# A change to a kernel

A Trainium2 kernel in Tile. Each change is traced through the code before it is run; then its result is given, and at the end why.

## The inputs

The reference program's inputs, by name, type and shape:

~~~text
r_user_embedding: float32 [1024, 128]
r_item_historical_embedding: float32 [1024, 100, 128]
r_item_embedding: float32 [1024, 128]
r_mask: int32 [1024, 100]
r_sequential_length: int32 [1024]
L0_rec_gru_Wih: float32 [384, 128]
L0_rec_gru_Whh: float32 [384, 128]
L0_rec_gru_bih: float32 [384]
L0_rec_gru_bhh: float32 [384]
L0_rec_att_W0: float32 [80, 512]
L0_rec_att_b0: float32 [80]
L0_rec_att_W1: float32 [40, 80]
L0_rec_att_b1: float32 [40]
L0_rec_att_W2: float32 [1, 40]
L0_rec_att_b2: float32 [1]
L0_rec_aug_Wr: float32 [128, 256]
L0_rec_aug_br: float32 [128]
L0_rec_aug_Wu: float32 [128, 256]
L0_rec_aug_bu: float32 [128]
L0_rec_aug_Wh: float32 [128, 256]
L0_rec_aug_bh: float32 [128]
L0_rec_ph_W0: float32 [200, 640]
L0_rec_ph_b0: float32 [200]
L0_rec_ph_W1: float32 [80, 200]
L0_rec_ph_b1: float32 [80]
L0_rec_ph_W2: float32 [1, 80]
L0_rec_ph_b2: float32 [1]
~~~

## The kernel

This version passes the check below. Parts that the changes do not touch are left out, as marked.

~~~python
from contextlib import ExitStack
import concourse.bass as bass
import concourse.tile as tile
from concourse import mybir
from concourse.bass import ts
from concourse.masks import make_identity
from concourse._compat import with_exitstack
F32 = mybir.dt.float32
BF16 = mybir.dt.bfloat16
I32 = mybir.dt.int32
U8 = mybir.dt.uint8
AF = mybir.ActivationFunctionType
ALU = mybir.AluOpType
AX = mybir.AxisListType
PSUM = bass.MemoryType.PSUM
DRAM = bass.MemoryType.DRAM
P = 128
B = 1024
T = 100
HB = 512
NH = B // HB
NG = B // P
GH = HB // P
R = 32
KH = HB // R
NK = B // R
A0, A1 = 80, 40
M0, M1 = 200, 80
MC = 100
QA, QB = (2, 3), (3, 2)
# ... lines 31 to 34 left out
SC = tuple(R * b + A1 - R for b in QB)
# ... lines 36 to 39 left out
ENDS = (*range(8, 81, 8), 86, 90, 93, 96, 98, T)
G = 4
WHOLE = 1
READ = [G] * WHOLE + [2 * G] * ((T - WHOLE * G) // (2 * G))
READ += [T - sum(READ)] * (sum(READ) < T)
FIRST = [sum(READ[:q]) for q in range(len(READ))]
AHEAD = 2
GATHER = 70
EIGHTH, LEAST = 8, R
ONE = 72
LINES = (((0, 2, 38), (16, 8, 41)), ((0, 40, 41),))
ROOM = [
# ... lines 52 to 54 left out
ALIVE = [[min(HB, 2 * -(-r // (2 * EIGHTH))) for r in room] for room in ROOM] + [[HB] * T]
WIDTHS = [[max(LEAST, n) for n in alive] for alive in ALIVE]
FREE_BANK, EARLY_BANKS, LATE_BANKS = 6, (2, 5, 6, 0), (3, 4, 1)
PR = P // NH
BQ = B // (P // R)
HALF_TIME = T // 2
@with_exitstack
def kernel_body(ctx: ExitStack, tc: tile.TileContext, a: dict, out: bass.AP):
    nc = tc.nc
    const = ctx.enter_context(tc.tile_pool(name="const", bufs=1))
    dram = ctx.enter_context(tc.tile_pool(name="dram", bufs=1, space=DRAM))
    keys_d = [
        dram.tile([B, n * P] if q < WHOLE else [NK * P, n * R], F32, name=f"keys_d{q}")
        for q, n in enumerate(READ)
    ]
    mask_d = dram.tile([T, B], BF16, name="mask_d")
    inv_d = dram.tile([B, 2], I32, name="inv_d")
    over_d = dram.tile([1, 1], I32, name="over_d")
    att_d = [dram.tile([T, HB], F32, name=f"att_d{i}") for i in range(NH)]
    pooled_d = [
        dram.tile([B, n], F32, name=f"pooled_d{j}") for j, n in enumerate((R, P - R))
    ]
    rlen_d = dram.tile([NG, P], F32, name="rlen_d")
    part_d = dram.tile([B, M0], F32, name="part_d")
    early_d = dram.tile([B, 1], F32, name="early_d")
    def load(name, shape, src=None, dt=F32):
        t = const.tile(shape, dt, name=name)
        nc.sync.dma_start(out=t, in_=a[name] if src is None else src)
        return t
    ident = const.tile([P, P], F32, name="ident")
    item = const.tile([P, B], F32, name="item")
    hist = const.tile([P, B], F32, name="hist")
    pooled = const.tile([P, NK, R], F32, name="pooled")
    idx = const.tile([P, GH, NH * 2], I32, name="idx")
    idx_k = const.tile([P, KH, NH], I32, name="idx_k")
    idx_p = const.tile([P, HB // PR], I32, name="idx_p")
    h_all = const.tile([P, NH, HB], F32, name="h_all")
    h3 = [h_all[:, i, :] for i in range(NH)]
    mid = ctx.enter_context(tc.tile_pool(name="mid", bufs=2))
    kx = ctx.enter_context(tc.tile_pool(name="kx", bufs=NH))
    later = {}
    def gather(dst, src, g, i):
        nc.gpsimd.indirect_dma_start(
            out=dst,
            out_offset=None,
            in_=src,
            in_offset=bass.IndirectOffsetOnAxis(ap=idx[:, g, 2 * i : 2 * i + 1], axis=0),
        )
    rows = {}
    def load_rows(q, i, width, tiles):
        n = READ[q]
        if q < WHOLE:
            r = rows[q, i] = tiles.tile([P, GH, n * P], F32, tag="once", name="rows")
# ... lines 108 to 112 left out
        some = [
            tiles.tile([P, KH // parts, n * R], F32, tag=tag, name="rows") for _ in range(parts)
        ]
        rows[q, i] = some
# ... lines 117 to 119 left out
    def load_row(q, i, k):
        some = rows[q, i]
        part, at = divmod(k, KH // len(some))
        r = some[part]
        if later.get("pace") is not None:
            nc.gpsimd.tensor_copy(r[:, at, 0:1], later["pace"])
        nc.gpsimd.indirect_dma_start(
            out=r[:, at, :],
            out_offset=None,
            in_=keys_d[q],
            in_offset=bass.IndirectOffsetOnAxis(ap=idx_k[:, k, i : i + 1], axis=0),
        )
    def all_of(steps):
        for _ in steps:
            pass
    def gru_phase(pools):
        wih = const.tile([P, 3, P], F32, name="wih")
        nc.sync.dma_start(out=wih, in_=a["wih"])
        xp = pools.enter_context(tc.tile_pool(name="xp", bufs=8))
        x_first = xp.tile([P, HB], F32, name="x")
# ... lines 140 to 142 left out
        x_second = xp.tile([P, HB], F32, name="x")
# ... lines 144 to 146 left out
        pre = pools.enter_context(tc.tile_pool(name="pre", bufs=1))
        brz = const.tile([P, 2], F32, name="brz")
        nc.gpsimd.memset(hist, 0.0)
        table = pre.tile([P, 1], F32, name="table")
        nc.scalar.activation(table, hist[:, 0:1], AF.Sigmoid)
        wk, wkq, wq, w12, bm = [], [], [], [], []
        for i in range(NH):
            for l, n in ((wk, "wk"), (wkq, "wkq"), (wq, "wq"), (w12, "w12_")):
                l.append(const.tile([P, P], F32, name=f"{n}{i}"))
                nc.gpsimd.memset(l[i], 0.0)
            bm.append(const.tile([P, 1], F32, name=f"bm{i}"))
            nc.gpsimd.memset(bm[i], 0.0)
        s_bs = []
        for j in range(2 * NH):
            s_bs.append(const.tile([P, HB], F32, name=f"s_b{j}"))
            nc.gpsimd.memset(s_bs[j], 0.0)
        q0 = pre.tile([P, B], F32, name="q0")
        hp = pools.enter_context(tc.tile_pool(name="hp", bufs=5))
        wp = pools.enter_context(tc.tile_pool(name="wp", bufs=2))
        sp = pools.enter_context(tc.tile_pool(name="sp", bufs=2))
        kp = pools.enter_context(tc.tile_pool(name="kp", bufs=3 * NH))
        ps = pools.enter_context(tc.tile_pool(name="ps", bufs=6, space=PSUM))
        pa = pools.enter_context(tc.tile_pool(name="pa", bufs=2, space=PSUM))
        idle = wp.tile([P, HB], F32, tag="kq", name="idle", bufs=2 * NH)
        nc.vector.memset(idle, 0.0)
        for _ in range(2):
            p = pa.tile([P, HB], F32, tag="a", name="pd")
# ... lines 174 to 193 left out
        def item_part():
            for i in range(NH):
                pq = ps.tile([P, HB], F32, tag="g", name="pq")
                nc.tensor.matmul(
                    pq, lhsT=wq[i], rhs=item[:, ts(i, HB)], start=True, stop=True
                )
                nc.scalar.activation(q0[:, ts(i, HB)], pq, AF.Identity, bias=bm[i])
        def load_later():
            once = dict(tag="once")
            mask_ti = mid.tile([T, B], I32, name="mask_ti", **once)
# ... lines 204 to 208 left out
            mask_tb = mid.tile([T, B], BF16, name="mask_tb", **once)
# ... lines 210 to 212 left out
            on = pre.tile([P, NK, T], U8, name="on")
            later["on"] = on
            for i in reversed(range(NH)):
                mask_i = mid.tile([P, KH, T], I32, name="mask_i", **once)
# ... lines 217 to 225 left out
            len_i = pre.tile([P, NG], I32, name="len_i")
            nc.sync.dma_start(out=len_i, in_=a["len_i"].rearrange("(g p) -> p g", p=P))
            step_i = pre.tile([P, T], I32, name="step_i")
            nc.gpsimd.iota(step_i, pattern=[[1, T]], base=0, channel_multiplier=0)
            ids = pre.tile([P, NG, 2], I32, name="ids")
            nc.gpsimd.iota(ids[:, :, 0], pattern=[[P, NG]], base=0, channel_multiplier=1)
            rooms = []
            for j, lines in enumerate(LINES):
                rooms.append(pre.tile([1, T], I32, name=f"room_i{j}"))
# ... lines 235 to 243 left out
            length = pre.tile([P, NG], F32, name="length")
            nc.scalar.copy(length, len_i)
            step = pre.tile([P, T], F32, name="step")
            nc.scalar.copy(step, step_i)
            own = pre.tile([P, NG], F32, name="own")
            nc.scalar.copy(own, ids[:, :, 0])
            room = []
            for j, room_i in enumerate(rooms):
                room.append(pre.tile([1, T], F32, name=f"room{j}"))
                nc.scalar.copy(room[-1], room_i)
            yield
            alive = mid.tile([P, NG, T], F32, name="alive", **once)
# ... lines 256 to 261 left out
            ones = pre.tile([P, 1], F32, name="ones")
            nc.gpsimd.memset(ones, 1.0)
            rlen = pre.tile([P, NG], F32, name="rlen")
            nc.vector.reciprocal(rlen, length)
            nc.sync.dma_start(out=rlen_d.rearrange("g p -> p g"), in_=rlen)
            len_r = mid.tile([P, B], I32, name="len_r", **once)
            nc.sync.dma_start(out=len_r, in_=a["len_i"].partition_broadcast(P))
            yield
            count = ps.tile([1, T], F32, tag="g", name="count")
# ... lines 271 to 274 left out
            over = pre.tile([1, len(LINES)], F32, name="over")
# ... lines 276 to 286 left out
            over_i = pre.tile([1, 1], I32, name="over_i")
# ... lines 288 to 290 left out
            order = mid.tile([P, B], F32, name="order", **once)
            nc.scalar.copy(order, len_r)
            yield
            row = mid.tile([P, B], F32, name="row", **once)
# ... lines 295 to 306 left out
            r3 = pre.tile([P, 1], F32, name="r3")
            quarter = pre.tile([P, 1], F32, name="quarter")
# ... lines 309 to 317 left out
            place = pre.tile([P, NG], F32, name="place")
# ... lines 319 to 326 left out
            rank = pre.tile([P, NG], F32, name="rank")
            rank_i = pre.tile([P, NG], I32, name="rank_i")
            for g in range(NG):
                above = mid.tile([P, B], F32, name="above", **once)
# ... lines 331 to 358 left out
            place_i = pre.tile([P, KH, NH, 2], I32, name="place_i")
            len_k = pre.tile([P, NK], I32, name="len_k")
# ... lines 361 to 371 left out
            last = pre.tile([P, NK], F32, name="last")
            nc.scalar.copy(last, len_k)
            column = pre.tile([P, R], F32, name="column")
            nc.vector.tensor_scalar(column, step[:, :R], quarter, None, ALU.add)
            yield
            used = pre.tile([P, NK, R], U8, name="used")
# ... lines 378 to 402 left out
        class Half:
            def __init__(self, i):
                self.i = i
                self.cols = ts(i, HB)
                self.ks = ts(i, KH)
                self.h = {}
                self.mv = self.copy = None
                self.first = {}
                self.todo = []
                self.x = {0: x_second if i else x_first}
                self.m = {}
                self.kt = {}
                self.s_bs = s_bs[i::NH]
            def load(self, t, again=False):
                if t or again:
                    x = xp.tile([P, HB], F32, name="x")
                    nc.sync.dma_start(out=x, in_=a["hist_x"][t][:, self.cols])
                    self.x[t] = x
            def load_mask(self, t):
                m = xp.tile([P, HB], BF16, name="m")
                nc.sync.dma_start(
                    out=m, in_=mask_d[t, self.cols].partition_broadcast(P)
                )
                self.m[t] = m
            def history(self, t):
                acc = hist[:, self.cols]
                x, m = self.x[t], self.m.pop(t)
                d = wp.tile([P, HB], F32, tag="kw", name="xm")
                nc.gpsimd.tensor_mul(d, x, m)
                nc.gpsimd.tensor_add(acc, acc, d)
            def gru(self, t, after_gate, after_sum):
                x = self.x[t]
                h = self.h[t - 1] if t else hist[:, self.cols]
                hn = hp.tile([P, HB], F32, tag="h", name="hn")
                self.h[t] = hn
                def gate(g, parts):
                    p = ps.tile([P, HB], F32, tag="g", name=f"ps{g}")
                    for j, (w, v) in enumerate(parts):
                        for q in range(P // R):
                            nc.tensor.matmul(
                                p[ts(q, R), :],
                                lhsT=w[:, g, ts(q, R)],
                                rhs=v,
                                start=(j == 0),
                                stop=(j == len(parts) - 1),
                            )
                    return p
                both = ((wih, x), (whh, h)) if t else ((wih, x),)
                pr = gate(0, both)
                r = wp.tile([P, HB], F32, tag="r", name="r")
                nc.scalar.activation(r, pr, AF.Sigmoid, bias=brz[:, 0:1])
# ... lines 454 to 456 left out
                pi = gate(2, ((wih, x),))
                pz = gate(1, both)
                u = wp.tile([P, HB], F32, tag="u", name="u")
                if t:
                    nc.vector.scalar_tensor_tensor(
# ... lines 462 to 464 left out
                        in1=r,
                        op0=ALU.add,
                        op1=ALU.mult,
                    )
# ... lines 469 to 474 left out
                d = wp.tile([P, HB], F32, tag="d", name="d")
                nc.vector.tensor_sub(d, h, pi)
                nc.vector.tensor_mul(d, pz, d)
                nc.vector.tensor_add(pi, pi, d)
                self.copy = hn, pi
                if t == T - 1 and self.i:
                    self.keep()
                kq = wp.tile([P, HB], F32, tag="kq", name="kq", bufs=2 * NH)
                nc.vector.tensor_mul(kq, pi, item[:, self.cols])
                self.first[t] = hn, kq
            def keep(self):
                if self.copy is not None:
                    nc.scalar.copy(*self.copy)
                    self.copy = None
            def transpose(self, t):
                q, n = divmod(t, G)
                h = self.h.pop(t) if t < T - 1 else self.h[t]
                if n == 0:
                    self.kt[q] = (kx if q % 4 == 1 else kp).tile(
                        [P, KH, G, R], F32, tag="kt", name="kt"
                    )
                kt = self.kt[q]
                nc.vector.transpose(kt[:, :, n, :], h.rearrange("p (k r) -> p k r", r=R))
                if q < WHOLE:
                    to = keys_d[q][self.cols, :].rearrange(
                        "(k r) (n a c) -> n a r k c", r=R, n=G, c=R
                    )
                    for p in range(P // R):
                        nc.sync.dma_start(
                            out=to[n, p], in_=kt[p * R : (p + 1) * R, :, n, :]
                        )
                elif n == G - 1 and t < T - 1:
                    self.store(q)
            def store(self, q):
                row, part = divmod(q - WHOLE, 2)
                nc.sync.dma_start(
                    out=keys_d[WHOLE + row].rearrange("(k p) m -> p k m", p=P)[
                        :, self.ks, ts(part, G * R)
                    ],
                    in_=self.kt[q].rearrange("p k n c -> p k (n c)"),
                )
            def pool(self, count, eng):
                while count and self.todo:
                    e, n, t = self.todo.pop(0)
                    count -= t is not None
                    acc = pooled[:, self.ks, :]
                    psum = eng is nc.vector and e[1] is not None
                    w = e[psum][:, self.ks, n].unsqueeze(2).to_broadcast(acc.shape)
                    if t is None:
                        eng.tensor_mul(acc, acc, w)
                        continue
                    k = self.kt[t // G][:, :, t % G, :]
                    if t == 0:
                        eng.tensor_mul(acc, k, w)
                    else:
                        if psum:
                            d = blocked(banks["kw"])
                        else:
                            d = wp.tile([P, KH, R], F32, tag="kw", name="kw")
                        eng.tensor_mul(d, k, w)
                        eng.tensor_add(acc, acc, d)
                    if t is not None and t % G == G - 1:
                        del self.kt[t // G]
            def load_features(self):
                self.rlen = xp.tile([P, HB], F32, tag="x", name="rlen")
                nc.sync.dma_start(
                    out=self.rlen,
                    in_=rlen_d.rearrange("g p -> (g p)")[self.cols].partition_broadcast(P),
                )
                self.user = xp.tile([P, HB], F32, tag="x", name="user")
                nc.sync.dma_start(out=self.user, in_=a["user"][:, self.cols])
            def cross_features(self):
                acc = hist[:, self.cols]
                nc.gpsimd.tensor_mul(acc, acc, self.rlen)
                self.cross = xp.tile([P, HB], F32, tag="x", name="cross")
                nc.gpsimd.tensor_mul(self.cross, item[:, self.cols], acc)
            def features(self, g):
                if g == 0:
                    self.part = kp.tile([P, GH, M0], F32, tag="kt", name="part")
                b = slice(self.i * HB + g * P, self.i * HB + (g + 1) * P)
                comb = (
                    self.user[:, ts(g, P)], item[:, b], hist[:, b], self.cross[:, ts(g, P)]
                )
                p = banks["f"][g % 2][:, :M0]
                for c, v in enumerate(comb):
                    nc.tensor.matmul(
# ... lines 561 to 566 left out
                yield
                nc.scalar.copy(self.part[:, g, :], p)
                if g == GH - 1:
                    nc.sync.dma_start(
                        out=part_d[self.cols, :].rearrange("(g p) f -> p g f", p=P),
                        in_=self.part,
                    )
                yield
        def blocked(t):
            return t.rearrange("p (k r) -> p k r", r=R)
        halves = [Half(i) for i in range(NH)]
        left = {}
        banks = {}
        def attend(t):
            p = left[t] = [pa.tile([P, HB], F32, tag="a", name="pm") for _ in halves]
            old = [half.mv if t else hist[:, half.cols] for half in halves]
            k_rows = slice(0 if t <= T else 2 * R, P)
            def pack(i, q, w, v, start, stop):
                s = ts(q, R)
                nc.tensor.matmul(p[i][s, :], lhsT=w[:, s], rhs=v, start=start, stop=stop)
            def first(i, q, j):
                if t < T:
                    w = (wk, wkq)[j][i]
                    pack(i, q, w, halves[i].first[t][j], j == 0 and q != QB[i], j == 1)
            def more(i, q):
                pack(i, q, w12[i][k_rows, :], old[i][k_rows, :], True, q == QA[i] or t >= T)
            for turn in range(2 * NH):
                i, j = divmod(turn, 2)
                for q in range(2):
                    first(i, q, j)
                if i == 0:
                    for q in range(2, P // R):
                        more((QA, QB)[j].index(q), q)
                else:
                    for q in range(2, P // R):
                        first(QB.index(q), q, j)
        blocks = [0, *ENDS]
        soft = {"stages": [], "exp": None, "j": 0}
        def take(t):
            if t < 0:
                return
            p = left.pop(t)
            rows = slice(0 if t < T else 2 * R, P)
            sums = []
            for half in halves:
                if t < T:
                    sums.append(wp.tile([P, HB], F32, name="f"))
                    nc.vector.tensor_add(sums[-1], p[half.i], q0[:, half.cols])
            for half in halves:
                half.mv = wp.tile([P, HB], F32, name="mv", bufs=4)
                to, of, bias = half.mv[rows, :], p[half.i][rows, :], bm[half.i][rows, :]
                if t < T:
                    nc.scalar.activation(to, sums[half.i], AF.Relu)
                else:
                    nc.scalar.activation(to, of, AF.Relu, bias=bias)
            s, j = t - 2, soft["j"]
            if s < 0:
                return
            for half in halves:
                nc.sync.dma_start(
                    out=s_bs[NH * (j % 2) + half.i].rearrange("(p r) f -> p r f", r=R)[
                        :, s - blocks[j], :
                    ],
                    in_=half.mv[SC[half.i] : SC[half.i] + 1, :]
                    .unsqueeze(1)
                    .to_broadcast([1, P // R, HB]),
                )
            if s == blocks[j + 1] - 1:
                softmax()
        def softmax():
            j = soft["j"]
            b0, b1 = blocks[j], blocks[j + 1]
            n, last = b1 - b0, b1 == T
            rows = n + (1 if j else 0)
            on = later["on"][:, :, b0:b1]
            top_old, den_old = soft.get("top"), soft.get("den")
            e = sp.tile([P, NK, 2 * G + 1], F32, name="e", bufs=3)
            both = e, None
            if banks:
                b = banks["e"].pop()
                both = e, b[:, : NK * (G + 1)].rearrange("p (k n) -> p k n", n=G + 1)
                e = both[1]
                top_n, den_n = (b[:, NK * m : NK * (m + 1)] for m in range(G + 1, G + 3))
            top = sp.tile([P, NK], F32, name="top", bufs=3)
            den = sp.tile([P, NK], F32, name="den", bufs=3)
            if both[1] is None:
                top_n, den_n = top, den
            soft.update(j=j + 1, top=top, den=den, e=both)
            def scores(i):
                ks = ts(i, KH)
                if banks:
                    pt = blocked(banks["pt"])
                else:
                    pt = pa.tile([P, KH, R], F32, tag="a", name="pt")
                nc.vector.transpose(
                    pt, s_bs[NH * (j % 2) + i].rearrange("p (k r) -> p k r", r=R)
                )
                nc.vector.tensor_mul(e[:, ks, :n], pt[:, :, :n], on[:, ks, :])
            def tops():
                scores(1)
                nc.vector.tensor_reduce(top_n, e[:, :, :n], AX.X, ALU.max)
                if j:
                    nc.vector.tensor_max(top, top_n, top_old)
                    nc.vector.tensor_sub(e[:, :, n], top_old, top_n)
                    if both[1] is not None:
                        nc.vector.tensor_scalar_min(e[:, :, n], e[:, :, n], 0.0)
                nc.vector.tensor_sub(
                    e[:, :, :n], e[:, :, :n], top.unsqueeze(2).to_broadcast([P, NK, n])
                )
                soft["exp"] = exponents
            def exponents():
                nc.scalar.activation(e[:, :, :rows], e[:, :, :rows], AF.Exp)
            def sums():
                nc.vector.tensor_mul(e[:, :, :n], e[:, :, :n], on)
                nc.vector.tensor_reduce(den_n, e[:, :, :n], AX.X, ALU.add)
                if j:
                    old = sp.tile([P, NK], F32, name="old")
                    nc.vector.tensor_mul(old, den_old, e[:, :, n])
                    nc.vector.tensor_add(den, den_n, old)
                if last:
                    nc.vector.reciprocal(den, den)
                    nc.vector.tensor_mul(
                        e[:, :, :rows],
                        e[:, :, :rows],
                        den.unsqueeze(2).to_broadcast([P, NK, rows]),
                    )
                if both[1] is not None:
                    nc.vector.tensor_copy(both[0][:, :, :rows], e[:, :, :rows])
                for half in halves:
                    if j:
                        half.todo.append((both, n, None))
                    half.todo += [(both, t - b0, t) for t in range(b0, b1)]
            soft["stages"] += [lambda: scores(0), tops, sums]
        def stage(count=1):
            for _ in range(count):
                if soft["stages"]:
                    soft["stages"].pop(0)()
        def exponents():
            if soft["exp"] is not None:
                soft["exp"]()
                soft["exp"] = None
        def nothing():
            pass
        rest = load_later()
        early = [load_rows(0, i, HB, mid) for i in range(NH)]
        more_early = load_rows(1, 0, HB, kx)
        def gather_early(n):
            for _ in range(n):
                next(more_early)
        late, again, early_from = 6, 24, 84
        for s in range(T):
# ... lines 718 to 721 left out
            def loads():
                for half in halves:
                    for m in range(1, AHEAD + 1) if s == 0 else (AHEAD,):
                        if s + m < T:
                            half.load(s + m)
                            if s + m >= late:
                                half.load_mask(s + m)
                    if s == T - AHEAD:
                        half.load_features()
                if more_history and due == 0:
                    halves[i].load(n, again=True)
                    halves[i].load_mask(n)
            def after_gate():
                halves[1].keep()
                if s:
                    take(s - 2)
                loads()
            staged = None
            for half in halves:
                half.gru(
                    s,
                    after_gate if half.i == 0 else halves[0].keep,
                    (lambda: half.transpose(s - 1)) if s else nothing,
                )
                if half.i == 0:
                    staged = bool(soft["stages"])
                    stage(0 if last else 1)
            exponents()
            if s == 0:
                attention_weights()
# ... lines 752 to 757 left out
            for n_x in range(s + (s > early_from), min(s + (s >= early_from), T - 1) + 1):
                for half in halves:
                    if n_x >= late:
                        half.history(n_x)
            for half in halves:
                if last:
                    half.cross_features()
            if s == T - 2:
                gather_early(4)
            for half in halves:
                half.pool(2 if len(half.todo) > 7 or s >= 92 else 1, nc.gpsimd)
                if s >= GATHER:
                    next(early[half.i], None)
            if more_history and due == 2:
                halves[i].history(n)
        all_of(rest)
        b = [ps.tile([P, HB], F32, tag="g", name="last") for _ in range(6)]
        banks.update(e=[b[0], b[5]], kw=b[4], pt=b[3], f=[b[1], b[2]])
        features = [half.features(g) for half in halves for g in range(GH)]
        def some(*these):
            for f in these:
                next(features[f])
        gather_early(4)
        some(0, 1)
        take(T - 2)
        attend(T - 1)
        stage(2)
        weights = soft["e"][0]
        exponents()
        some(0, 1)
        some(2, 3)
        take(T - 1)
        some(2, 3)
        attend(T)
        some(4)
        for half in halves:
            half.transpose(T - 1)
        stage()
        n = ENDS[-3] - ENDS[-4] + 1
        copy = banks["e"][0][:, : NK * n].rearrange("p (k n) -> p k n", n=n)
        nc.vector.tensor_copy(copy, weights[:, :, :n])
        for half in halves:
            half.todo = [
                ((w[0], copy if w[0] is weights else None), n, t) for w, n, t in half.todo
            ]
        halves[0].pool(T, nc.gpsimd)
        halves[1].pool(1, nc.vector)
        stage()
        take(T)
        some(4)
        attend(T + 1)
        some(5, 6)
        stage()
        take(T + 1)
        exponents()
        some(5, 6)
        some(7)
        for half in halves:
            half.store((T - 1) // G)
        halves[1].pool(T, nc.vector)
        stage()
        gather_early(3)
        halves[0].pool(T, nc.gpsimd)
        some(7)
        stage(2)
        exponents()
        stage()
        halves[0].pool(T, nc.gpsimd)
        halves[1].pool(T, nc.vector)
        gather_early(3)
        for half in reversed(halves):
            t = blocked(s_bs[NH * (soft["j"] % 2) + half.i])
            nc.vector.tensor_mul(t, later["used"][:, half.ks, :], pooled[:, half.ks, :])
            first, others = (
                d[half.cols, :].rearrange("(k r) (p c) -> p r k c", r=R, c=R) for d in pooled_d
            )
            nc.sync.dma_start(out=first[0], in_=t[:R])
            later["att", half.i] = [
                (others[p - 1], t[p * R : (p + 1) * R]) for p in range(1, P // R)
            ]
        for to, t in later["att", 1]:
            nc.sync.dma_start(out=to, in_=t)
    def augru_phase(pools, widths, alive):
        qp = pools.enter_context(tc.tile_pool(name="qp3", bufs=4 * NH))
        fp = pools.enter_context(tc.tile_pool(name="fp3", bufs=NH))
        wp = pools.enter_context(tc.tile_pool(name="wp3", bufs=3))
        sp = pools.enter_context(tc.tile_pool(name="sp3", bufs=2))
        kp = pools.enter_context(tc.tile_pool(name="kp3", bufs=4))
        minus = [wp.tile([P, P], F32, name=f"minus{j}", bufs=1) for j in range(2)]
        one = min((t for t in range(T) if widths[t] <= ONE), default=T)
        sums = {}
        ps = [
            pools.enter_context(tc.tile_pool(name=f"ps3_{n}", bufs=1, space=PSUM))
            for n in range(7)
        ]
        pa = pools.enter_context(tc.tile_pool(name="pa3", bufs=1, space=PSUM))
        wr, wu, wh = later["wr"], later["wu"], later["wh"]
        keys, att, opened, resets, states = {}, {}, {}, {}, {}
        later["pace"] = None
        ring = [*LATE_BANKS, *EARLY_BANKS]
        def bank(name, n=None):
            if n is None:
                n = ring.pop(0)
                ring.append(n)
            return ps[n].tile([P, HB], F32, tag="g", name=name)
        def first_step(i):
            k = keys.pop((0, i))
            gates = []
            for j, (n, f) in enumerate((("u", AF.Sigmoid), ("h", AF.Tanh))):
                if j:
                    p = pa.tile([P, HB], F32, tag="a", name=f"p{n}")
                else:
                    p = bank(f"p{n}", FREE_BANK)
                nc.tensor.matmul(p, lhsT=later["w" + n][:, 1, :], rhs=k, start=True, stop=True)
                gate = fp.tile([P, HB], F32, name=f"first_{n}")
                nc.scalar.activation(gate, p, f, bias=later["b" + n])
                gates.append(gate)
            return gates
        def gather_weights(i):
            r = wp.tile([P, GH, P], F32, tag="att_r", name="att_r", bufs=2)
            for g in range(GH):
                gather(r[:, g, :R], pooled_d[0], g, i)
            return r
        def gather_more():
            for i in range(NH):
                for g in range(GH):
                    r = sorted_rows[i][:, g, R:]
                    nc.gpsimd.tensor_copy(r[:, 0:1], later["pace"])
                    gather(r, pooled_d[1], g, i)
                    yield
        def weight_row(t, i, p):
            for g in range(GH):
                nc.tensor.matmul(
                    p[:, ts(g, P)],
                    lhsT=sorted_rows[i][:, g, t : t + 1].to_broadcast([P, P]),
                    rhs=ident,
                    start=True,
                    stop=True,
                )
        def first_state(i, p):
            weight_row(0, i, p)
            u, h = gates[i]
            nc.vector.tensor_mul(p, p, u)
            nc.vector.tensor_mul(h3[i], p, h)
        def first_weights(i, p):
            weight_row(1, i, p)
            at = att[1, i] = wp.tile([P, HB], F32, name="at", bufs=6)
            nc.scalar.copy(at, p)
        def store_weights(i, p, t0=0, t1=R):
            n = t1 - t0
            for g in range(GH):
                nc.tensor.transpose(p[:n, ts(g, P)], sorted_rows[i][:, g, t0:t1], ident)
            rows_t = wp.tile([P, HB], F32, tag="att_t", name="att_t", bufs=2)
            nc.vector.tensor_copy(rows_t[:n, :], p[:n, :])
            nc.sync.dma_start(out=att_d[i][t0:t1], in_=rows_t[:n, :])
            if t0 == 0:
                load_att(2, i)
        def load_att(t, i):
            w = widths[t]
            if t >= one and i:
                at = att.pop((t, 0))
            else:
                at = wp.tile([P, HB], F32, name="at", bufs=6)
            att[t, i] = at
            if t >= one:
                at = at[:, ts(i, P)]
            nc.sync.dma_start(
                out=at[:, :w], in_=att_d[i][t, :w].partition_broadcast(P)
            )
        def load_key(t, i, n=None):
            q = max(j for j, first in enumerate(FIRST) if first <= t)
            w, m, r = widths[t], t - FIRST[q], rows[q, i]
            if t >= one and i:
                k = keys.pop((t, 0))
            else:
                k = qp.tile([P, HB], F32, name="k3")
            keys[t, i] = k
            if t >= one:
                k = k[:, ts(i, P)]
            if q < WHOLE:
                p = pa.tile([P, HB], F32, tag="a", name="pk3") if n is None else bank("pk3", n)
                for g in range(-(-w // P)):
                    nc.tensor.transpose(p[:, ts(g, P)], r[:, g, ts(m, P)], ident)
                nc.scalar.copy(k[:, :w], p[:, :w])
            else:
                w, n = -(-w // R), KH // len(r)
                for j, part in enumerate(r):
                    u = min(w - j * n, n)
                    if u > 0:
                        nc.vector.transpose(
                            k.rearrange("p (k r) -> p k r", r=R)[:, j * n : j * n + u, :],
                            part[:, :u, ts(m, R)],
                        )
        def open_gates(t, i, banks=(None,) * 3):
            k = keys.pop((t, i))[:, : widths[t]]
            for m, name, n in zip((wr, wh, wu), ("pr", "ph", "pu"), banks):
                p = opened[t, i, name] = bank(name, n)[:, : widths[t]]
                nc.tensor.matmul(p, lhsT=m[:, 1, :], rhs=k, start=True, stop=False)
        def close_gate(t, i, name, m, v):
            p = opened.pop((t, i, name))
            nc.tensor.matmul(p, lhsT=m[:, 0, :], rhs=v, start=False, stop=True)
            return p
        def open_state(t, i):
            r, u, rest = resets.pop((t, i))
            ph = close_gate(t, i, "ph", wh, r)
            c = wp.tile([P, HB], F32, name="c3")[:, : widths[t]]
            nc.scalar.activation(c, ph, AF.Tanh, bias=later["bh"])
            states[i] = u, c, rest, h3[i][:, : widths[t]]
        def half_step(t, i):
            w, h = widths[t], h3[i][:, : widths[t]]
            before, after = ((t - 1, 1), (t, 1)) if i == 0 else ((t, 0), (t + 1, 0))
            if before in resets:
                open_state(*before)
            pr = close_gate(t, i, "pr", wr, h)
            pu = close_gate(t, i, "pu", wu, h)
            nc.scalar.activation(pr, pr, AF.Sigmoid, bias=later["br"])
            nc.scalar.activation(pu, pu, AF.Sigmoid, bias=later["bu"])
            state = states.pop(1 - i, None)
            if state is not None:
                nc.vector.tensor_mul(state[0], state[0], state[1])
            r = wp.tile([P, HB], F32, name="r3")[:, :w]
            nc.vector.tensor_mul(r, h, pr)
            if state is not None:
                nc.vector.tensor_sub(state[3], state[0], state[2])
            if t == 1 and i == 0:
                store_weights(0, pa.tile([P, HB], F32, tag="a", name="pw"))
                first_state(1, spare)
            elif t == 1:
                first_weights(1, spare)
            nc.vector.tensor_mul(pu, pu, att.pop((t, i))[:, :w])
            rest = wp.tile([P, HB], F32, name="rest")[:, :w]
            nc.vector.scalar_tensor_tensor(
                out=rest, in0=pu, scalar=1.0, in1=h, op0=ALU.subtract, op1=ALU.mult
            )
            later["pace"] = rest[:, 0:1]
            resets[t, i] = r, pu, rest
            if after[0] < min(T, one) and (*after, "pr") not in opened:
                open_gates(*after)
            elif after[0] == one < T:
                open_both(one, "pr", "pu", "ph")
            if t == 1 and i:
                store_weights(1, spare)
            if t + 2 < T:
                load_att(t + 2, i)
            if t == FIRST[1] - 1:
                load_key(t + 1, i)
            if FIRST[1] - 2 < t < T - 2:
                load_key(t + 2, i)
        def both(tile, w, step=None):
            step = step or w
            return tile[:, : NH * step].rearrange("p (i w) -> p i w", i=NH)[:, :, :w]
        def open_both(t, *names):
            w = widths[t]
            for name in names:
                p = opened[t, name] = bank(name)
                m = {"pr": wr, "ph": wh, "pu": wu}[name]
                nc.tensor.matmul(
                    both(p, w), lhsT=m[:, 1, :], rhs=both(keys[t, 1], w, P),
                    start=True, stop=False,
                )
        def add_both(t, name, m, v, stop):
            w = widths[t]
            nc.tensor.matmul(
                both(opened[t, name], w), lhsT=m, rhs=v[:, :, :w], start=False, stop=stop
            )
        def whole_step(t):
            w = widths[t]
            h = h_all[:, :, :w]
            last = sums.pop(t - 1, None)
            if last is None:
                add_both(t, "pr", wr[:, 0, :], h, True)
                add_both(t, "pu", wu[:, 0, :], h, True)
            else:
                c, rest, old = last
                add_both(t, "pr", wr[:, 0, :], c, True)
                add_both(t, "pu", wu[:, 0, :], c, True)
                nc.vector.tensor_sub(old, c, rest)
            pr, pu = (both(opened.pop((t, name)), w) for name in ("pr", "pu"))
            nc.scalar.activation(pr, pr, AF.Sigmoid, bias=later["br"])
            nc.scalar.activation(pu, pu, AF.Sigmoid, bias=later["bu"])
            if t + 1 < T:
                open_both(t + 1, "pr", "pu")
            if t + 2 < T:
                load_key(t + 2, 0)
            tile = wp.tile([P, HB], F32, name="r3")
            r = both(tile, w)
            nc.vector.tensor_mul(r, h, pr)
            nc.vector.tensor_mul(pu, pu, both(att.pop((t, 1)), w, P))
            later["pace"] = tile[:, 0:1]
            rest = both(wp.tile([P, HB], F32, name="rest"), w)
            nc.vector.scalar_tensor_tensor(
                out=rest, in0=pu, scalar=1.0, in1=h, op0=ALU.subtract, op1=ALU.mult
            )
            add_both(t, "ph", wh[:, 0, :], r, True)
            c = both(wp.tile([P, HB], F32, name="c3"), w)
            nc.scalar.activation(
                c, both(opened.pop((t, "ph")), w), AF.Tanh, bias=later["bh"]
            )
            if t + 1 < T:
                open_both(t + 1, "ph")
                add_both(t + 1, "pr", minus[0], rest, False)
                add_both(t + 1, "pu", minus[1], rest, False)
            if t + 2 < T:
                load_key(t + 2, 1)
                for i in range(NH):
                    load_att(t + 2, i)
            nc.vector.tensor_mul(c, pu, c)
            sums[t] = c, rest, h
        def last_state(i):
            u, c, rest, h = states.pop(i)
            nc.vector.tensor_mul(u, u, c)
            nc.vector.tensor_sub(h, u, rest)
        def predict(g, last=False):
# ... lines 1071 to 1073 left out
            def of_pool(name):
                return bank(name) if last else pa.tile([P, HB], F32, tag="a", name=name)
            def rows_of(out_ap, in_ap, o, i):
                nc.gpsimd.indirect_dma_start(
                    out=out_ap,
                    out_offset=o and bass.IndirectOffsetOnAxis(ap=idx_p[:, g : g + 1], axis=0),
                    in_=in_ap,
                    in_offset=i and bass.IndirectOffsetOnAxis(ap=idx_p[:, g : g + 1], axis=0),
                )
            part = sp.tile([P, M0], F32, tag=f"part_{tag}", name="part3")
            rows_of(part, part_d, None, True)
            yield
            f0 = sp.tile([MC, n, P], F32, name="f0")
            p0 = [of_pool("p0") for _ in range(n if last else 1)]
            p0 = [p0[j if last else 0][:MC, ts(0 if last else j, P)] for j in range(n)]
            def of_part(j):
                nc.tensor.matmul(
                    p0[j], lhsT=part[:, ts(j, MC)], rhs=ident, start=True, stop=False
                )
            def of_state(j, i):
                nc.tensor.matmul(
                    p0[j][:, ts(i, PR)],
                    lhsT=m0[:, 4, ts(j, MC)],
                    rhs=h3[i][:, ts(g, PR)],
                    start=False,
                    stop=i == NH - 1,
                )
            if last and one < T:
                for j in range(n):
                    of_part(j)
                yield
                for j in range(n):
                    nc.tensor.matmul(
                        p0[j].rearrange("p (i r) -> p i r", i=NH),
                        lhsT=m0[:, 4, ts(j, MC)],
                        rhs=h_all[:, :, ts(g, PR)],
                        start=False,
                        stop=True,
                    )
# ... lines 1113 to 1137 left out
            f1 = sp.tile([M1, P], F32, name="f1")
# ... lines 1139 to 1143 left out
            y = sp.tile([P, 1], F32, name="y")
# ... lines 1145 to 1163 left out
        def last_places():
            own = sp.tile([P, 1], F32, name="own3", bufs=1)
            nc.gpsimd.tensor_copy(own, idx_p[:, 0:1])
            later["places"] = []
            for i in range(NH):
                row = wp.tile([P, HB], F32, tag="att_r", name="places", bufs=2)
                nc.gpsimd.iota(
                    row,
                    pattern=[[1, HB]],
# ... lines 1173 to 1175 left out
                )
                nc.gpsimd.tensor_scalar(row, row, own, None, ALU.is_equal)
                later["places"].append(row)
        def earlier_results():
            later["all_y"] = wp.tile([P, BQ], F32, tag="att_t", name="all_y", bufs=2)
            nc.sync.dma_start(
                out=later["all_y"],
                in_=early_d.rearrange("(q c) o -> q (o c)", c=BQ)
                .unsqueeze(1)
                .to_broadcast([P // R, R, BQ]),
            )
        def gathers(q):
            for i in range(NH):
                yield from load_rows(q, i, widths[FIRST[q]], kp)
        def spread(q):
            ahead = 3 if widths[FIRST[q]] > HB // 2 else 4
            n = NH * -(-widths[FIRST[q]] // R)
            return spread_over(n, NH * (FIRST[q] - FIRST[q - 1] + 1 - ahead))
        def spread_over(n, slots):
            done = [-(-j * n // slots) for j in range(slots + 1)]
            return [b - a for a, b in zip(done, done[1:])]
        for i in range(NH):
            load_key(0, i, (None, FREE_BANK)[i])
        gates = [first_step(i) for i in range(NH)]
        for i in range(NH):
            load_key(1, i, (FREE_BANK, None)[i])
        for to, t in later["att", 0]:
            nc.scalar.dma_start(out=to, in_=t)
        sorted_rows = [gather_weights(i) for i in range(NH)]
        for k in range(14, KH):
            load_row(1, 0, k)
        for i in range(NH):
            load_key(2, i, (FREE_BANK, None)[i])
        open_gates(1, 1, EARLY_BANKS)
        open_gates(1, 0, LATE_BANKS)
        for i in range(NH):
            load_key(3, i)
        spare = bank("spare", EARLY_BANKS[-1])
        first_state(0, pa.tile([P, HB], F32, tag="a", name="first"))
        first_weights(0, spare)
        ahead = load_rows(1, 1, widths[FIRST[1]], kp)
        due = spread_over(-(-widths[FIRST[1]] // R), NH * (FIRST[1] - 2))
        more = gather_more()
        jobs, final = [], None
        for t in range(1, T):
            if t == one:
                open_state(t - 1, 1)
                last_state(1)
            if t + 1 in FIRST[1:-1]:
                all_of(ahead)
                ahead, due = gathers(FIRST.index(t + 1) + 1), spread(FIRST.index(t + 1) + 1)
            for i in range(NH):
                if t < one:
                    half_step(t, i)
                elif i == 0:
                    whole_step(t)
                for _ in range(due.pop(0) if due else 0):
                    next(ahead, None)
                if t > FIRST[1]:
                    next(more, None)
                if t == FIRST[2]:
                    store_weights(i, pa.tile([P, HB], F32, tag="a", name="pw"), R, T)
                for n, job in enumerate(list(jobs)):
                    job[0] += 1
                    if n == 0 and job[0] > 2 * G and next(job[1], job) is job:
                        jobs.remove(job)
            left = alive[t + 1] if t + 1 < T else 0
            for g in range(1, HB // PR):
# ... lines 1244 to 1250 left out
            if t == HALF_TIME:
                last_places()
                for m, to in zip((wr, wu), minus):
                    nc.gpsimd.tensor_scalar_mul(to, m[:, 0, :], -1.0)
        for _, job in jobs:
            all_of(job)
# ... lines 1257 to 1268 left out
    def augru(n):
        with ExitStack() as pools, tc.manual_schedule():
            augru_phase(pools, WIDTHS[n], ALIVE[n])
# ... lines 1272 to 1279 left out
def _laid_out(np, r):
    def blocks(w, k):
        return w.reshape(w.shape[0], k, -1).transpose(2, 1, 0)
    def gates(w):
        return w.reshape(3, P, P).transpose(2, 0, 1)
    w = {k[len("L0_rec_") :]: v for k, v in r.items() if k.startswith("L0_rec_")}
    d = {
        "hist_x": r["r_item_historical_embedding"].transpose(1, 2, 0),
        "user": r["r_user_embedding"].T,
        "item": r["r_item_embedding"].T,
        "mask": r["r_mask"],
        "mask_ti": r["r_mask"].T,
# ... lines 1292 to 1316 left out
def kernel(**inputs):
# ... lines 1318 to 1321 left out
    from concourse.bass_utils import run_bass_kernel_spmd as _run
    nc = _bacc.Bacc("TRN2", target_bir_lowering=False, num_devices=1)
    arrays, args = {}, {}
    laid = _laid_out(_np, {k: _np.asarray(v) for k, v in inputs.items()})
    for name, v in laid.items():
        arrays[f"in_{name}"] = v
        args[name] = nc.dram_tensor(
            f"in_{name}", v.shape, _mybir.dt.from_np(v.dtype), kind="ExternalInput"
        ).ap()
    out = nc.dram_tensor("out_0", (B,), F32, kind="ExternalOutput").ap()
# ... lines 1332 to 1336 left out
~~~

## The check

Each version is built for the chip and then run in the instruction-level simulator with its race detector on. The run must end, and the outputs must be finite and agree with the reference within bounds. A version can fail by a data race, a semaphore race, a deadlock, NaN or inf, wrong values, a read of memory that it has not written, or a refusal by the build. The simulator fills memory that was never written with NaN and refuses most reads of bytes that still belong to an earlier tile. Tile gives a tile its slot at its first write; tiles of one tag take their slots in the order in which the code first writes them, while other ready work may be reordered; a deadlock over slots is found when the kernel is built. The race detector takes semaphore waits and drains, with what follows from them, as order. Queue order serves between TensorE's matmuls and transposes, except in the row-tile case below; on another engine it does not order a compute instruction's write after an earlier compute instruction's read, whatever the distance. It also counts as data races, when nothing orders them, two engines on one PSUM bank and 32-partition quadrant, reads included; two matmuls from different row tiles of one tiling mode into one bank and quadrant; and two Pool instructions in which different Q7 cores both read or both write the same 16 partitions, the cores being counted from each operand's start partition. A wait on an engine's compute instruction covers its earlier compute instructions. Most reads of SBUF or PSUM bytes last written under another tensor's name are refused, padding included.

## Change 1, to the kernel above

~~~diff
--- before.py
+++ after.py
@@ -590,8 +590,16 @@
                     pack(i, q, w, halves[i].first[t][j], j == 0 and q != QB[i], j == 1)
             def more(i, q):
                 pack(i, q, w12[i][k_rows, :], old[i][k_rows, :], True, q == QA[i] or t >= T)
+            def query(i, *groups):
+                for q in groups:
+                    pack(i, q, wq[i], item[:, halves[i].cols], False, False)
             for turn in range(2 * NH):
                 i, j = divmod(turn, 2)
+                if j and T - 2 <= t < T:
+                    query(i, 0, 1)
+                    if i:
+                        query(1, QB[1])
+                        query(0, QB[0])
                 for q in range(2):
                     first(i, q, j)
                 if i == 0:
@@ -609,13 +617,13 @@
             rows = slice(0 if t < T else 2 * R, P)
             sums = []
             for half in halves:
-                if t < T:
+                if t < T - 2:
                     sums.append(wp.tile([P, HB], F32, name="f"))
                     nc.vector.tensor_add(sums[-1], p[half.i], q0[:, half.cols])
             for half in halves:
                 half.mv = wp.tile([P, HB], F32, name="mv", bufs=4)
                 to, of, bias = half.mv[rows, :], p[half.i][rows, :], bm[half.i][rows, :]
-                if t < T:
+                if t < T - 2:
                     nc.scalar.activation(to, sums[half.i], AF.Relu)
                 else:
                     nc.scalar.activation(to, of, AF.Relu, bias=bias)
@@ -678,10 +686,17 @@
                 nc.scalar.activation(e[:, :, :rows], e[:, :, :rows], AF.Exp)
             def sums():
                 nc.vector.tensor_mul(e[:, :, :n], e[:, :, :n], on)
-                nc.vector.tensor_reduce(den_n, e[:, :, :n], AX.X, ALU.add)
+                f, old = e, None
+                if banks and both[1] is None:
+                    b = banks["e"][0]
+                    f = soft["copy"] = b[:, : NK * rows].rearrange("p (k n) -> p k n", n=rows)
+                    old = b[:, HB - NK :]
+                    nc.vector.tensor_copy(f, e[:, :, :rows])
+                nc.vector.tensor_reduce(den_n, f[:, :, :n], AX.X, ALU.add)
                 if j:
-                    old = sp.tile([P, NK], F32, name="old")
-                    nc.vector.tensor_mul(old, den_old, e[:, :, n])
+                    if old is None:
+                        old = sp.tile([P, NK], F32, name="old")
+                    nc.vector.tensor_mul(old, den_old, f[:, :, n])
                     nc.vector.tensor_add(den, den_n, old)
                 if last:
                     nc.vector.reciprocal(den, den)
@@ -785,17 +800,15 @@
         weights = soft["e"][0]
         exponents()
         some(0, 1)
-        some(2, 3)
+        some(2)
         take(T - 1)
-        some(2, 3)
+        some(2)
         attend(T)
-        some(4)
+        some(3)
         for half in halves:
             half.transpose(T - 1)
         stage()
-        n = ENDS[-3] - ENDS[-4] + 1
-        copy = banks["e"][0][:, : NK * n].rearrange("p (k n) -> p k n", n=n)
-        nc.vector.tensor_copy(copy, weights[:, :, :n])
+        copy = soft["copy"]
         for half in halves:
             half.todo = [
                 ((w[0], copy if w[0] is weights else None), n, t) for w, n, t in half.todo
@@ -804,21 +817,22 @@
         halves[1].pool(1, nc.vector)
         stage()
         take(T)
-        some(4)
+        some(3)
         attend(T + 1)
-        some(5, 6)
+        some(4, 5)
         stage()
+        exponents()
         take(T + 1)
-        exponents()
-        some(5, 6)
-        some(7)
+        some(4, 5)
+        some(6, 7)
+        halves[1].pool(1, nc.vector)
+        stage()
+        halves[0].pool(T, nc.gpsimd)
+        gather_early(2)
+        halves[1].pool(2, nc.vector)
+        some(6, 7)
         for half in halves:
             half.store((T - 1) // G)
-        halves[1].pool(T, nc.vector)
-        stage()
-        gather_early(3)
-        halves[0].pool(T, nc.gpsimd)
-        some(7)
         stage(2)
         exponents()
         stage()
@@ -835,8 +849,6 @@
             later["att", half.i] = [
                 (others[p - 1], t[p * R : (p + 1) * R]) for p in range(1, P // R)
             ]
-        for to, t in later["att", 1]:
-            nc.sync.dma_start(out=to, in_=t)
     def augru_phase(pools, widths, alive):
         qp = pools.enter_context(tc.tile_pool(name="qp3", bufs=4 * NH))
         fp = pools.enter_context(tc.tile_pool(name="fp3", bufs=NH))
@@ -1199,10 +1211,8 @@
         gates = [first_step(i) for i in range(NH)]
         for i in range(NH):
             load_key(1, i, (FREE_BANK, None)[i])
-        for to, t in later["att", 0]:
-            nc.scalar.dma_start(out=to, in_=t)
         sorted_rows = [gather_weights(i) for i in range(NH)]
-        for k in range(14, KH):
+        for k in range(13, KH):
             load_row(1, 0, k)
         for i in range(NH):
             load_key(2, i, (FREE_BANK, None)[i])
@@ -1231,6 +1241,9 @@
                     whole_step(t)
                 for _ in range(due.pop(0) if due else 0):
                     next(ahead, None)
+                if t == FIRST[1] - 2:
+                    for to, of in later["att", i]:
+                        nc.sync.dma_start(out=to, in_=of)
                 if t > FIRST[1]:
                     next(more, None)
                 if t == FIRST[2]:
~~~

### Trace

1. Hunks in order.
 - `attend`: `query` adds start=False matmuls of `wq[i]` and `item` into `p[i]` (tag "a"), for t = 98, 99.
 - `take`: for t >= 98 it drops the `q0` add and uses `bias=bm` instead.
 - `sums`: for a block whose `both[1]` is None once `banks` exists, it copies `e` into `banks["e"][0]` (b[0]) and takes `old` from its last 32 columns.
 - Tail: feature generators regrouped; `copy = soft["copy"]`; an early `exponents()`; pools and `store` moved; one `gather_early(3)` becomes 2.
 - `later["att", 1]` stores leave the gru tail and `later["att", 0]` stores leave the augru start. Both go to `t == FIRST[1] - 2` on sync.
 - `range(14, KH)` becomes `range(13, KH)`.

2. PSUM flags in `attend(98)`. Does each queried quadrant have exactly one start, placed before the query?
 - i=0: turn 0 issues `first(0,0,0)` and `first(0,1,0)` with start True, then `more(0,2)` and `more(1,3)`, the QA groups, start and stop True.
 - Turn 1 issues `query(0,0,1)`, `first(0,q,1)` with stop True, then `more(1,2)` and `more(0,3)`, the QB groups, start True and stop False.
 - Turn 2 issues `first(1,0..1,0)` with start True, then `first(1,2,0)` and `first(0,3,0)` with start False, since q == QB[i].
 - Turn 3 issues `query(1,0,1)`, `query(1,2)`, `query(0,3)`, then the j=1 matmuls with stop True.
 - Every query therefore falls between its quadrant's start and its last matmul. The Trainium skill's PSUM page says a first_mm matmul clears bits over the bank and only the quadrants it writes. Outputs are 32 partitions each, so a start in quadrant 3 leaves the others' sums alone.

3. Operands and row tiles. `wq[i][:, s]` is [128, 32] and `item[:, cols]` is [128, 512], both F32. `k_rows` is the full 128 for t <= 100, so all matmuls of these steps use one row tile. `query` is legal.

4. Is the sum the same as before? `q0` was `wq.T @ item + bm`, added over all 128 rows. Now groups 0, 1 and QB get the `wq` product, and every row gets `bm` through the activation. The QA group gets no product, so equality needs zero `wq` columns there. `wq` is memset to 0 and filled in `attention_weights`, which is left out. The printed structure gives QA only `w12`, with no `first` matmul, so layer 1 has no unit there. `attend` and `take` agree on the range: query for 98 <= t < 100, the bias path for t >= 98. At t = 97 the old path holds on both sides.

5. Which block meets the new branch of `sums`? `take(t)` closes the block ending at t-1.
 - The end 96 closes in `take(97)`, at s = 99 inside the loop, before `banks`. Its `both` is (e, None), j = 13, n = 3, rows = 4.
 - The visible `stage(0 if last else 1)` runs none of its stages if `last` is s = 99. That definition is left out, but the tail's `stage(2)` for scores and tops fits it.
 - `take(98)` closes nothing. `take(99)` closes the end 98 and pops b[5], leaving `banks["e"] = [b[0]]`.
 - The next `stage()` is `sums` of block 13: f = b[0] columns 0..127, old = columns 480..511. They are disjoint, and the old expression also gave n = 4.

6. Operand rules in that `sums`. The copy reads SBUF and writes F32 PSUM. The reduce reads `f`. The multiply reads SBUF `den_old` and PSUM `f[:, :, 3]`. The add reads SBUF `den_n` and PSUM `old`. Each has at most one PSUM tensor input, as the PSUM page requires. `f[:, :, 3]` was copied because rows = 4. `soft["copy"]` is set before `copy = soft["copy"]` reads it, and `weights` was captured before `take(T - 1)` replaced `soft["e"]`.

7. Does the last block overwrite `copy` in b[0] too early? `take(T + 1)` pops b[0], but only its stages write it.
 - Stages queued then: sums14, scores15, tops15, sums15. The single `stage()` runs sums14; `stage(2)` runs scores15 and tops15, which write b[0].
 - Vector pooling of half 1 before that is 1 + 1 + 2 = 4 counted entries, against t = 93, 94, 95. The None entry costs nothing, so one leftover can be absorbed.
 - Leftovers: block 90..92 closes at s = 96. One stage a step puts its sums by s = 98, and two pools a step give 90, 91 at 98 and 92 at 99. Block 86..89 sums by 95 and is used up by 96; block 80..85 sums by 91 and is used up by 94. So no leftover remains.
 - The calls then take 93; 94; and 95 followed by 96 from block 14, whose weights are in b[5] after sums14. `copy` is finished before scores15, and Tile orders that write after the reads.

8. Does a moved `store` lose `kt[24]`? It is deleted only at t = 99. Before `store`, half 0 pools at most 97 and half 1 at most 96. `transpose(T - 1)` ran earlier. Both halves still hold it.

9. Moved `exponents()`. tops14 sets `soft["exp"]`, it runs at once, and `take(T + 1)` does not touch it. sums14 comes later. For `s_bs`, `take(T)` writes parity 1 for block 15 after block 13's scores; block 14's parity 0 is read by then and reused only at the end.

10. Features. Calls: 0,1 twice; 2 twice; 3 twice; 4,5 twice; 6,7 twice. Banks alternate b[1], b[2], and each pair's copies are issued before the next matmul on that bank. Part tiles in `kp`: kt 23 and 24 for two halves plus two parts make 6, equal to `bufs=3 * NH`.

11. Gathers. 4 + 4 + 2 + 3 = 13, matching `range(13, KH)`; the old total was 14 with 14. The yields of `load_rows` are partly left out, but the old pairing fixes one row per `next`. `later["pace"]` is None for row 13, so that copy is skipped.

12. Moved attention stores. Sources are `s_bs` const tiles, alive through augru and not rewritten by the printed lines. At t = 2 both i emit them into `pooled_d[1]`; the first reader is `next(more)` at t > 4, so t = 5. Tile places the completion wait between the sync DMAs and Pool's gathers. t = 2 runs in every variant, since the store block sits in the common i loop. Eight gathers at two a step end at t = 8, before `store_weights(..., R, T)` at t = 12. On sync nothing ahead of them waits on a later gather, so no cycle appears.

13. Forecast: a pass. The riskiest new access is the copy in b[0], which the final block reuses; `halves[1].pool(2, nc.vector)` ahead of `stage(2)` closes it. Remaining doubt is the unseen schedule lines and the contents of `wq`, where a fault would show as wrong values.

Verdict before the run: it passes the check (chance of passing: 83 in 100).

### Result

The version passed the check. It also gave the right result on a Trainium2 chip.

## Why change 1 passed

A near version read memory that it had not written, or went out of bounds:

~~~text
RuntimeError: Attempt to read data for psum tensor pm_14328 (id: 1027) accessed memory that's potentially conflicting with
  - pm_14174 (line 581, id: 1017)
~~~

From that version to this one:

~~~diff
--- before.py
+++ after.py
@@ -589,8 +589,11 @@
                     w = (wk, wkq)[j][i]
                     pack(i, q, w, halves[i].first[t][j], j == 0 and q != QB[i], j == 1)
+            def more(i, q):
+                pack(i, q, w12[i][k_rows, :], old[i][k_rows, :], True, q == QA[i] or t >= T)
             def query(i, *groups):
                 for q in groups:
                     pack(i, q, wq[i], item[:, halves[i].cols], False, False)
-            def more(i, q):
+            for turn in range(2 * NH):
+                i, j = divmod(turn, 2)
                 if j and T - 2 <= t < T:
                     query(i, 0, 1)
@@ -598,7 +601,4 @@
                         query(1, QB[1])
                         query(0, QB[0])
-                pack(i, q, w12[i][k_rows, :], old[i][k_rows, :], True, q == QA[i] or t >= T)
-            for turn in range(2 * NH):
-                i, j = divmod(turn, 2)
                 for q in range(2):
                     first(i, q, j)
@@ -1236,7 +1236,4 @@
                 ahead, due = gathers(FIRST.index(t + 1) + 1), spread(FIRST.index(t + 1) + 1)
             for i in range(NH):
-                if t == FIRST[1] - 2:
-                    for to, of in later["att", i]:
-                        nc.sync.dma_start(out=to, in_=of)
                 if t < one:
                     half_step(t, i)
@@ -1245,4 +1242,7 @@
                 for _ in range(due.pop(0) if due else 0):
                     next(ahead, None)
+                if t == FIRST[1] - 2:
+                    for to, of in later["att", i]:
+                        nc.sync.dma_start(out=to, in_=of)
                 if t > FIRST[1]:
                     next(more, None)
~~~

The easiest place to break is the position of `query` in `attend`. It issues `pack(i, q, wq[i], item[:, halves[i].cols], False, False)`, which adds where the bit is set, and in this kernel the bank's earlier tile left the bits set, so each quadrant needs its opening matmul first. In the passing version the query stands in the `turn` loop under `if j`. `query(0, 0, 1)` follows turn 0's `first(0, q, 0)`, and `query(1, 0, 1)` follows turn 2's. `query(1, QB[1])` and `query(0, QB[0])` follow turn 1's `more(1, 2)` and `more(0, 3)`, which start those quadrants with stop False. `take` then drops `q0` for t = 98 and 99, because that product is already in PSUM.

In the near version the same lines sat inside `more`. In turn 1, `more(1, 2)` therefore called `query(1, 0, 1)` before turn 2 had started quadrants 0 and 1 of `p[1]`, and queried `p[1]` quadrant 2 and `p[0]` quadrant 3 ahead of the starts in `more`. Adding reads what the bank holds: the message has `pm_14328` reading bytes still held by `pm_14174`. Likely this is `p[1]`, quadrant 0.

The Trainium skill's PSUM page gives the rule: a matmul without first_mm adds where the bit is set, and a first_mm matmul overwrites. On a chip the later starts would erase those queries (not run).

The trace in hindsight. The forecast was right. Step 2 decided it: it placed every query after its quadrant's start and before its last matmul, which is exactly the order the near version broke. Step 13 ranked the copy in `b[0]` as riskiest, while the run that failed concerned the query; both are closed by the trace. One clause of step 9 is too early: at `take(T)` only `scores(0)` of block 14 has run, and half 1's parity 0 is read later, in `tops`; nothing rewrites parity 0 before the end, so its conclusion holds. The recount agrees: block 13 has rows = 4, using columns 0..127 and 480..511; the gathers total 4 + 4 + 2 + 3 = 13; the stores at t = 2 precede the first `next(more)` at t = 5. Step 4 rested on `attention_weights`, step 5 on the unseen `last`, step 11 on part of `load_rows`. The result settles these doubts as far as the check's bounds reach.

To carry over. When a bias or query product is moved into a PSUM accumulation as start=False matmuls, list per tile and quadrant the order of start, added matmul and last matmul, including calls made for the other half from a shared helper.
